# Two PSUM buffers for the layer-0 output product, a bias written by ScalarE, one transpose bank in the x phase, and a new split of the low parts

A Trainium2 kernel in raw Bass, reviewed for correctness before it was run.

## The reference

~~~python
import numpy as np
import jax
import jax.numpy as jnp
def _softmax(x, axis=-1):
    return jax.nn.softmax(x, axis=axis)
def _gelu(x):
    return jax.nn.gelu(x, approximate=True)
def _silu(x):
    return jax.nn.silu(x)
def _sigmoid(x):
    return jax.nn.sigmoid(x)
def _layernorm(x, axis=-1, eps=1e-05):
    m = jnp.mean(x, axis=axis, keepdims=True)
    v = jnp.var(x, axis=axis, keepdims=True)
    return (x - m) / jnp.sqrt(v + eps)
def _scatter_add(tgt, idx, src, axis=0):
    return tgt.at[idx].add(src)
def _segment_sum(src, seg, n):
    return jax.ops.segment_sum(src, seg, n)
kernel_name = 'mk_conv_seq_d2_conv_nhwc128_r2_6e53fd'
def setup_inputs(seed: int=0):
    np.random.seed(seed)
    _w = jnp.asarray
    def _rec_inputs():
        import jax
        import jax.numpy as jnp
        _gk = jax.random.key(seed)
        x = -0.000125 + 0.9999 * jax.random.normal(jax.random.fold_in(_gk, 1), (1, 256, 256, 64), jnp.float32)
        return x
    x = _rec_inputs()
    def _L0_conv_setup():
        import jax, jax.numpy as jnp
        import numpy as np
        C_Z = 64
        C_HID = 64
        def _layer_norm(x, w, b, eps=1e-05):
            mu = jnp.mean(x, axis=-1, keepdims=True)
            var = jnp.mean(jnp.square(x - mu), axis=-1, keepdims=True)
            return (x - mu) * jax.lax.rsqrt(var + eps) * w + b
        key = jax.random.key(seed)
        ks = jax.random.split(key, 8)
        B, N = (1, 256)
        z = jax.random.normal(ks[0], (B, N, N, C_Z), dtype=jnp.float32)
        mask = jnp.ones((B, N, N), dtype=jnp.float32)
        s = 0.02
        params = {'ln_w': jnp.ones((C_Z,), jnp.float32), 'ln_b': jnp.zeros((C_Z,), jnp.float32), 'W_ap': jax.random.normal(ks[1], (C_Z, C_HID), jnp.float32) * s, 'b_ap': jnp.zeros((C_HID,), jnp.float32), 'W_ag': jax.random.normal(ks[2], (C_Z, C_HID), jnp.float32) * s, 'b_ag': jnp.zeros((C_HID,), jnp.float32), 'W_bp': jax.random.normal(ks[3], (C_Z, C_HID), jnp.float32) * s, 'b_bp': jnp.zeros((C_HID,), jnp.float32), 'W_bg': jax.random.normal(ks[4], (C_Z, C_HID), jnp.float32) * s, 'b_bg': jnp.zeros((C_HID,), jnp.float32), 'W_z': jax.random.normal(ks[5], (C_HID, C_Z), jnp.float32) * s, 'b_z': jnp.zeros((C_Z,), jnp.float32)}
        return {'z': z, 'mask': mask, **params}
    _L0_conv_all = _L0_conv_setup()
    _L0_conv_in = {k: v for k, v in _L0_conv_all.items() if k in ('mask', 'ln_w', 'ln_b', 'W_ap', 'b_ap', 'W_ag', 'b_ag', 'W_bp', 'b_bp', 'W_bg', 'b_bg', 'W_z', 'b_z')}
    del _L0_conv_all
    def _L1_conv_setup():
        import jax, jax.numpy as jnp
        import numpy as np
        EPS = 1e-05
        def _layernorm(x, w, b):
            m = jnp.mean(x, axis=-1, keepdims=True)
            v = jnp.mean(jnp.square(x - m), axis=-1, keepdims=True)
            return (x - m) * jax.lax.rsqrt(v + EPS) * w + b
        key = jax.random.key(seed)
        ks = jax.random.split(key, 8)
        N, S, Z, E = (1, 256, 64, 64)
        scale = 0.02
        return {'pair_repr': jax.random.normal(ks[0], (N, S, S, Z), dtype=jnp.float32), 'ln1_w': jnp.ones((Z,), jnp.float32), 'ln1_b': jnp.zeros((Z,), jnp.float32), 'left1': jax.random.normal(ks[1], (Z, E), jnp.float32) * scale, 'left2': jax.random.normal(ks[2], (Z, E), jnp.float32) * scale, 'right1': jax.random.normal(ks[3], (Z, E), jnp.float32) * scale, 'right2': jax.random.normal(ks[4], (Z, E), jnp.float32) * scale, 'ln2_w': jnp.ones((E,), jnp.float32), 'ln2_b': jnp.zeros((E,), jnp.float32), 'out_w': jax.random.normal(ks[5], (E, Z), jnp.float32) * scale, 'gate': jax.random.normal(ks[6], (Z, Z), jnp.float32) * scale}
    _L1_conv_all = _L1_conv_setup()
    _L1_conv_in = {k: v for k, v in _L1_conv_all.items() if k in ('ln1_w', 'ln1_b', 'left1', 'left2', 'right1', 'right2', 'ln2_w', 'ln2_b', 'out_w', 'gate')}
    del _L1_conv_all
    return {'x': x, 'L0_conv_mask': _L0_conv_in['mask'], 'L0_conv_ln_w': _L0_conv_in['ln_w'], 'L0_conv_ln_b': _L0_conv_in['ln_b'], 'L0_conv_W_ap': _L0_conv_in['W_ap'], 'L0_conv_b_ap': _L0_conv_in['b_ap'], 'L0_conv_W_ag': _L0_conv_in['W_ag'], 'L0_conv_b_ag': _L0_conv_in['b_ag'], 'L0_conv_W_bp': _L0_conv_in['W_bp'], 'L0_conv_b_bp': _L0_conv_in['b_bp'], 'L0_conv_W_bg': _L0_conv_in['W_bg'], 'L0_conv_b_bg': _L0_conv_in['b_bg'], 'L0_conv_W_z': _L0_conv_in['W_z'], 'L0_conv_b_z': _L0_conv_in['b_z'], 'L1_conv_ln1_w': _L1_conv_in['ln1_w'], 'L1_conv_ln1_b': _L1_conv_in['ln1_b'], 'L1_conv_left1': _L1_conv_in['left1'], 'L1_conv_left2': _L1_conv_in['left2'], 'L1_conv_right1': _L1_conv_in['right1'], 'L1_conv_right2': _L1_conv_in['right2'], 'L1_conv_ln2_w': _L1_conv_in['ln2_w'], 'L1_conv_ln2_b': _L1_conv_in['ln2_b'], 'L1_conv_out_w': _L1_conv_in['out_w'], 'L1_conv_gate': _L1_conv_in['gate']}
def reference(x, L0_conv_mask, L0_conv_ln_w, L0_conv_ln_b, L0_conv_W_ap, L0_conv_b_ap, L0_conv_W_ag, L0_conv_b_ag, L0_conv_W_bp, L0_conv_b_bp, L0_conv_W_bg, L0_conv_b_bg, L0_conv_W_z, L0_conv_b_z, L1_conv_ln1_w, L1_conv_ln1_b, L1_conv_left1, L1_conv_left2, L1_conv_right1, L1_conv_right2, L1_conv_ln2_w, L1_conv_ln2_b, L1_conv_out_w, L1_conv_gate):
    import jax
    import jax.numpy as jnp
    def _L0_conv_ref(z, mask, ln_w, ln_b, W_ap, b_ap, W_ag, b_ag, W_bp, b_bp, W_bg, b_bg, W_z, b_z):
        import jax, jax.numpy as jnp
        import numpy as np
        C_Z = 64
        C_HID = 64
        def _layer_norm(x, w, b, eps=1e-05):
            mu = jnp.mean(x, axis=-1, keepdims=True)
            var = jnp.mean(jnp.square(x - mu), axis=-1, keepdims=True)
            return (x - mu) * jax.lax.rsqrt(var + eps) * w + b
        z_norm = _layer_norm(z, ln_w, ln_b)
        m = mask[..., None]
        a = (z_norm @ W_ap + b_ap) * jax.nn.sigmoid(z_norm @ W_ag + b_ag) * m
        b = (z_norm @ W_bp + b_bp) * jax.nn.sigmoid(z_norm @ W_bg + b_bg) * m
        out = jnp.einsum('bikc,bkjc->bijc', a, b)
        return z + (out @ W_z + b_z)
    def _L1_conv_ref(pair_repr, ln1_w, ln1_b, left1, left2, right1, right2, ln2_w, ln2_b, out_w, gate):
        import jax, jax.numpy as jnp
        import numpy as np
        EPS = 1e-05
        def _layernorm(x, w, b):
            m = jnp.mean(x, axis=-1, keepdims=True)
            v = jnp.mean(jnp.square(x - m), axis=-1, keepdims=True)
            return (x - m) * jax.lax.rsqrt(v + EPS) * w + b
        residual = pair_repr
        x = _layernorm(pair_repr, ln1_w, ln1_b)
        left = jax.nn.sigmoid(x @ left1) * (x @ left2)
        right = jax.nn.sigmoid(x @ right1) * (x @ right2)
        p = jnp.einsum('nsre,nkre->nske', left, right)
        p = _layernorm(p, ln2_w, ln2_b)
        g = jax.nn.sigmoid(jnp.einsum('nsrz,zy->nsry', x, gate))
        q = jnp.einsum('nrse,ez->nsrz', p, out_w) * g
        return residual + q
    def _gn(v, G=32, eps=1e-05):
        B_, H_, W_, C_ = v.shape
        g = v.reshape(B_, H_, W_, G, C_ // G)
        m = jnp.mean(g, axis=(1, 2, 4), keepdims=True)
        s = jnp.var(g, axis=(1, 2, 4), keepdims=True)
        return ((g - m) / jnp.sqrt(s + eps)).reshape(v.shape)
    def _ln_c(v, eps=1e-06):
        m = jnp.mean(v, axis=-1, keepdims=True)
        s = jnp.var(v, axis=-1, keepdims=True)
        return (v - m) / jnp.sqrt(s + eps)
    def _ln_t(v, eps=1e-05):
        m = jnp.mean(v, axis=-1, keepdims=True)
        s = jnp.var(v, axis=-1, keepdims=True)
        return (v - m) / jnp.sqrt(s + eps)
    def _to_tokens(v):
        B_, H_, W_, C_ = v.shape
        return v.reshape(B_, H_ * W_, C_)
    def _from_tokens(t, like):
        return t.reshape(like.shape)
    x = _L0_conv_ref(x, L0_conv_mask, L0_conv_ln_w, L0_conv_ln_b, L0_conv_W_ap, L0_conv_b_ap, L0_conv_W_ag, L0_conv_b_ag, L0_conv_W_bp, L0_conv_b_bp, L0_conv_W_bg, L0_conv_b_bg, L0_conv_W_z, L0_conv_b_z)
    x = _L1_conv_ref(x, L1_conv_ln1_w, L1_conv_ln1_b, L1_conv_left1, L1_conv_left2, L1_conv_right1, L1_conv_right2, L1_conv_ln2_w, L1_conv_ln2_b, L1_conv_out_w, L1_conv_gate)
    return x
_drawn_inputs = setup_inputs
def setup_inputs(seed=0):
    import zlib
    import numpy as np
    out = dict(_drawn_inputs(seed))
    spreads = {'L0_conv_ln_w': (1.0, 0.6),
     'L0_conv_ln_b': (0.0, 0.313),
     'L0_conv_b_ap': (0.0, 0.1),
     'L0_conv_b_ag': (0.0, 2.0),
     'L0_conv_b_bp': (0.0, 0.1),
     'L0_conv_b_bg': (0.0, 0.8),
     'L0_conv_b_z': (0.0, 0.1),
     'L1_conv_ln1_w': (1.0, 0.6),
     'L1_conv_ln1_b': (0.0, 0.291),
     'L1_conv_ln2_w': (1.0, 0.6),
     'L1_conv_ln2_b': (0.0, 0.8)}
    factors = {'L0_conv_W_ag': 8.0,
     'L0_conv_W_bg': 8.0,
     'L1_conv_left1': 8.0,
     'L1_conv_right1': 8.0,
     'L1_conv_gate': 8.0}
    for name, (base, spread) in spreads.items():
        noise = np.random.default_rng([zlib.crc32(name.encode()), seed]).standard_normal(out[name].shape)
        drawn = base * np.exp(spread * noise) if base else spread * noise
        out[name] = jnp.asarray(drawn.astype(out[name].dtype))
    for name, factor in factors.items():
        out[name] = (out[name] * factor).astype(out[name].dtype)
    return out
~~~

## The kernel before

This version passed the check below.

Parts that the change does not touch are left out, as marked.

~~~python
from contextlib import ExitStack
import concourse.bass as bass
from concourse import mybir
F32 = mybir.dt.float32
BF16 = mybir.dt.bfloat16
ALU = mybir.AluOpType
ACT = mybir.ActivationFunctionType
P = 128
C = 64
N = 256
HALVES = N // P
EPS = 1e-5
ROOT_C = C ** 0.5
NEWTON = -0.375 ** 0.5
GUESS = 520673632.0
I32 = mybir.dt.int32
COLS = 8
STEPS = P // COLS
GRP = 16
GROUPS = P // GRP
CHUNKS = HALVES * GROUPS
CG = 8
GROUPS_C = C // CG
RING = 4
CHUNK_RING = 4
STAGED = 4
START = 4
def after(n):
    return START + 1 + n
QUADRANTS = [("z", 0, 0), ("z", 1, 0), ("z", 0, 1), ("z", 1, 1),
             ("x", 0, 0), ("x", 1, 0), ("x", 1, 1), ("x", 0, 1),
             ("p", 1, 1), ("p", 1, 0), ("p", 0, 0), ("p", 0, 1)]
X_BASE, P_BASE, LAST_BASE, M_END = 4 * STEPS, 8 * STEPS, 11 * STEPS, 12 * STEPS
# ... lines 34 to 48 left out
DIRECT = 2 * CHUNKS
K_END = 8 * CHUNKS
LOAD_OF = {}
# ... lines 52 to 58 left out
FIRST_OF = {}
LAST_OF = {}
# ... lines 61 to 63 left out
NEEDS = [2 * CHUNKS, 3 * CHUNKS, 4 * CHUNKS, 4 * CHUNKS, 6 * CHUNKS, 7 * CHUNKS, 8 * CHUNKS, 8 * CHUNKS]
RESTORED = {3: "lhs", 7: "rhs"}
UNITS = 2 * GROUPS_C
Z_LAGS = dict(load=-2, stats=0, centre=1, norm=2, high=2, low=3, turn_x=3, xt=4,
              col=4, store=5, project=4, gates=5, make=6)
X_LAGS = dict(turn=0, turn_out=0, mix=1, load=1, add=2, keep=3, stats=3, root=3, centre=4,
              norm=4, high=4, low=5, turn_x=6, xt=6, store=7, project=0, gates=0, make=1)
P_LAGS = dict(stats=0, root=0, centre=0, norm=1, turn=1, turn_out=2, mix=2, spread=-1,
              gate=1, gate_out=3, scale=3, load=3, residual=4, store=5, gate_load=-3, project=0, gates=1, make=1)
LATE_Z_LAGS = dict(Z_LAGS, turn_x=4, xt=5, col=5, store=6)
LAGS = {
# ... lines 75 to 129 left out
Z_HALF, Z_LATE = 52, 56
OTHERS_AT = 5
ACT_LOADS = 3
OTHERS_GAP = 3
OTHERS_DONE = OTHERS_AT + 4 * OTHERS_GAP
TICKS = schedule()
T_END = len(TICKS)
# ... lines 137 to 148 left out
DUE_STEPS, DUE_HALVES, TICK_OF = due_stages()
# ... lines 150 to 160 left out
POOL_MASKS = 3 * C // 4
MASK_FIRST = 22
def pool_masks_at(t):
    return range(max(0, t - MASK_FIRST), min(POOL_MASKS, t - MASK_FIRST + 1))
VECTOR_MASKS = {0: ("lhs", 1, 2), 1: ("lhs", 0, 2), 2: ("rhs", 0, 2)}
# ... lines 166 to 175 left out
def source_of(n):
    layer, _, kind, half, _, other = chunk_of(FIRST_OF[n])
    rh, ch = (half, other) if kind == "row" else (other, half)
    return QUADRANTS.index(("z" if layer == 0 else "x", rh, ch))
def load_tick(n):
    stored = TICK_OF[("store", "step", STEPS * (source_of(n) + 1) - 1)]
# ... lines 182 to 185 left out
LOADS_AT = {}
for _n in sorted(FIRST_OF):
    LOADS_AT.setdefault(load_tick(_n), []).append(_n)
def count_groups():
    groups, before = 0, {}
    for _, _, halves, unit, _ in TICKS:
        for h in halves:
            before[h] = groups
        if unit and unit[1] % 2:
            groups += 1
    return before
GROUPS_BEFORE = count_groups()
def first_after_contraction(h):
    return GROUPS_BEFORE[h] != GROUPS_BEFORE.get(h - 2, 0)
def centre_on_pool(m):
    return m < P_BASE or m >= LAST_BASE
def by_newton(m):
    return m < X_BASE or m >= LAST_BASE
def newton_pair(m):
    return m // 2 if m < X_BASE else (m - LAST_BASE + X_BASE) // 2
def steps_of_pair(pair):
    m = 2 * pair
    return (m, m + 1) if m < X_BASE else (m - X_BASE + LAST_BASE, m - X_BASE + LAST_BASE + 1)
def low_on_pool(m):
    return m < X_BASE and m % 2 == 1 or X_BASE + 3 * STEPS <= m < P_BASE
LOWERED = [sum(low_on_pool(n) == low_on_pool(m) for n in range(m + 1)) for m in range(P_BASE)]
CENTRED = []
for _m in range(M_END):
    CENTRED.append(sum(centre_on_pool(n) == centre_on_pool(_m) for n in range(_m + 1)))
def triangle_layers(nc, x, mask, ln_w, ln_b, W_ap, b_ap, W_ag, b_ag, W_bp, b_bp, W_bg, b_bg,
                    W_z, b_z, ln1_w, ln1_b, left1, left2, right1, right2, ln2_w, ln2_b, out_w,
                    gate, out):
    x3, out3 = x[0], out[0]
    xt_dram = [nc.dram_tensor(f"xt{n}", [HALVES, P, GROUPS, N, GRP], BF16).ap() for n in range(2)]
    xcol_dram = nc.dram_tensor("xcol", [HALVES, P, P, P], BF16).ap()
    x1_dram = nc.dram_tensor("x1", [N, N, C], F32).ap()
    spill_dram = [nc.dram_tensor(f"spill{n}", [P, HALVES, C, P], F32).ap() for n in range(2)]
    with ExitStack() as ctx:
        def sb(name, shape, dt=F32):
            return ctx.enter_context(nc.sbuf_tensor(name, shape, dt))
        def sem(name):
            return ctx.enter_context(nc.semaphore(name))
        operand = {"lhs": sb("lhs", [P, HALVES, C, P]), "rhs": sb("rhs", [P, HALVES, C, P])}
        quad = sb("quad", [P, P, C])
        lhs_0 = operand["lhs"][:, 0].rearrange("p c j -> p (c j)")
        quad_0 = quad[:, :, :].rearrange("p j c -> p (j c)")
        def quadrant(q):
# ... lines 233 to 236 left out
            return (quad_0 if q < 4 else lhs_0).rearrange("p (j c) -> p j c", c=C)
        def operand_of(layer, op, kh):
            if layer == 1 and op == "lhs" and kh == 0:
                return quad_0.rearrange("p (c j) -> p c j", j=P)
            return operand[op][:, kh]
        chunk = sb("chunk", [P, CHUNK_RING, P * GRP], BF16)
        staged = sb("staged", [P, STAGED - 1, P * COLS], BF16)
        sig = sb("sig", [P, 2, C, COLS])
        masks = sb("masks", [P, 2, HALVES, N])
        mask_kj, mask_ki = masks[:, 0], masks[:, 1]
        xin = sb("xin", [P, RING, COLS, C])
        xc = sb("xc", [P, 2, COLS, C])
        split = sb("split", [P, 2, COLS, 2, C], BF16)
        gt = split[:, :, :, :, :].bitcast(F32).rearrange("p b t a c -> p b t (a c)")
        xt = sb("xt", [P, 2, GROUPS, GRP, GRP], BF16)
        gchunk = xt[:, 0].rearrange("p g j r -> p (g j r)")
        gspread = [xt[:, 1].rearrange("p g j r -> p (g j r)"),
                   masks[:, :, :, :].rearrange("p a h n -> p (a h n)").bitcast(BF16)]
        opair = sb("opair", [P, COLS // 2, P])
        stats = sb("stats", [P, 4, COLS, 3])
        rstd = sb("rstd", [P, 2, COLS])
        guess, square = sb("guess", [P, 2, COLS]), sb("square", [P, 2, COLS])
        var = sb("var", [P, 2, COLS])
        ident = sb("ident", [P, P])
        ident_b = sb("ident_b", [P, P], BF16)
        ones_b = sb("ones_b", [P, P], BF16)
        w_both = sb("w_both", [P, 2, 2, 2 * C], BF16)
        w_lhs = [sb("w_lhs0", [P, 2, 2 * C], BF16), w_both[:, :, 0]]
        w_rhs = [sb("w_rhs0", [P, 2, 2 * C], BF16), w_both[:, :, 1]]
        w_gate = sb("w_gate", [P, 2, C], BF16)
        w_out = [sb(f"w_out{n}", [P, P]) for n in range(2)]
        w_pairs = sb("w_pairs", [P, P])
        bz_rows = sb("bz_rows", [P, C], BF16)
        ln2 = sb("ln2", [P, 2])
        c_eps = sb("c_eps", [P, COLS])
        minus_half = sb("minus_half", [P, COLS])
        banks = [ctx.enter_context(nc.psum_tensor(f"bank{n}", [P, 2, 512], F32)) for n in range(2)]
        ps_t = ctx.enter_context(nc.psum_tensor("ps_t", [P, COLS // 2, P], F32))
        ps_w = ctx.enter_context(nc.psum_tensor("ps_w", [P, COLS, C], F32))
        newton_p = ps_w[:, 0:2, :].rearrange("p a c -> p (a c)")[:, 0:8 * COLS].rearrange(
            "p (n s t) -> p n s t", n=4, s=2)
        newton_b = banks[0][:, 0, 0:8 * COLS].rearrange("p (n s t) -> p n s t", n=4, s=2)
        ps_x = ctx.enter_context(nc.psum_tensor("ps_x", [P, 2, COLS, P], BF16))
        ps_g = [ps_x[:, n].bitcast(F32).rearrange("p t c -> p (t c)").rearrange(
            "p (t c) -> p t c", c=C) for n in range(2)]
        first_loaded, loaded = sem("first_loaded"), sem("loaded")
        zeroed = sem("zeroed")
        idents, basics = sem("idents"), sem("basics")
        prep_p, prep_a, prep_pe = sem("prep_p"), sem("prep_a"), sem("prep_pe")
        scaled_a, kept_a, masks_turned = sem("scaled_a"), sem("kept_a"), sem("masks_turned")
        ready = sem("ready")
        x_landed = [sem(f"x_landed{n}") for n in range(RING)]
        x_stored = [sem(f"x_stored{n}") for n in range(RING)]
        chunk_landed = [sem(f"chunk_landed{n}") for n in range(CHUNK_RING)]
        gchunk_landed = [sem(f"gchunk_landed{n}") for n in range(2)]
        gate_spread = sem("gate_spread")
        xt_stored = [sem(f"xt_stored{n}") for n in range(2)]
        col_done = sem("col_done")
        col_stored = [sem(f"col_stored{n}") for n in range(4)]
        spilled = [[sem(f"spilled{n}{kh}") for kh in range(HALVES)] for n in range(2)]
        restored = [sem(f"restored{n}") for n in range(GROUPS_C)]
        stats_done, var_done, rooted = sem("stats_done"), sem("var_done"), sem("rooted")
        newton, rooted_z = sem("newton"), sem("rooted_z")
        centred_v, centred_p = sem("centred_v"), sem("centred_p")
        normed, high_done = sem("normed"), sem("high_done")
        low_v, low_p = sem("low_v"), sem("low_p")
        x_turned, xt_done = sem("x_turned"), sem("xt_done")
        projected, gated, made = sem("projected"), sem("gated"), sem("made")
        masked_p, masked_v = sem("masked_p"), sem("masked_v")
        contracted, quad_done = sem("contracted"), sem("quad_done")
        turned, turned_out = sem("turned"), sem("turned_out")
        mixed, added = sem("mixed"), sem("added")
        gate_mm, gate_sig, scaled, summed = (sem("gate_mm"), sem("gate_sig"), sem("scaled"),
                                             sem("summed"))
        def low_by(m):
            if m < 0:
                return low_v, START
            return low_p if low_on_pool(m) else low_v, START + LOWERED[m]
        def centred_by(m):
            if m < 0:
                return centred_v, START
            return centred_p if centre_on_pool(m) else centred_v, START + CENTRED[m]
        def newton_of(pair):
            return newton_p if 2 * pair < X_BASE else newton_b
        normed_p = ps_t[:, :, :].rearrange("p n (a c) -> p (n a) c", c=C)
        NORMED_P = OTHERS_DONE + 2
        def normed_of(m):
            if NORMED_P <= m < X_BASE and not low_on_pool(m):
                return normed_p
            return xc[:, m % 2]
# ... lines 327 to 331 left out
        at = [0]
        def temp(rows, width):
            at[0] += width
            assert at[0] <= P * C
# ... lines 336 to 340 left out
        OWN_STAGED = Z_LATE
# ... lines 342 to 347 left out
        sets = [
            (w_lhs[0], W_ag, W_ap, b_ag, b_ap, 0), (w_rhs[0], W_bg, W_bp, b_bg, b_bp, 0),
            (w_lhs[1], right1, right2, None, None, 1), (w_rhs[1], left1, left2, None, None, 1),
            (w_gate, gate, None, None, None, 1),
        ]
        raw = [temp(C, C if s[2] is None else 2 * C) for s in sets]
        scaled_w = [temp(C, C if s[2] is None else 2 * C) for s in sets]
        bias_row = [temp(1, 2 * C) if s[3] is not None else None for s in sets]
        norm_w = [temp(C, 1) for _ in range(2)]
        norm_b = [temp(C, 1) for _ in range(2)]
        fold = temp(C, P)
        put_bias = [temp(C, P) for _ in range(2)]
        bz = temp(P, C)
        bz_rest = [temp(P, C) for _ in range(2)]
        bz_part = [temp(P, C // 2).bitcast(BF16) for _ in range(3)]
        prep_ps = [ps_t[:, 0], banks[0][:, 1, 0:2 * C], ps_t[:, 1], ps_t[:, 2], ps_t[:, 3]]
        PAIRED = X_BASE + 2 * STEPS + 1
        opair_2 = masks[:, 0].rearrange("p h n -> p (h n)").rearrange("p (n k) -> p n k", k=P)
        def opair_of(m):
            return opair_2 if PAIRED <= m < P_BASE and m % 2 else opair[:, :, :]
        def pairs_of_buffers(m):
            return 2 if PAIRED <= m < P_BASE else 1
        def gchunk_of(w):
            return gchunk if w < CHUNKS else chunk[:, w % 2]
        def column(v):
# ... lines 373 to 375 left out
        def set_loads(n):
            dst, wg, wv, bg, bv, layer = sets[n]
            todo = [(raw[n][:, 0:C], wg)]
            if wv is not None:
# ... lines 380 to 386 left out
        FIRST_SET, OTHER_SETS = 1, (0, 2, 3, 4)
# ... lines 388 to 391 left out
        for n, v in enumerate((ln2_w, ln2_b)):
            act_loads += [(ln2[h * C:(h + 1) * C, n:n + 1], column(v)) for h in range(2)]
        act_loads.append((bz, row(b_z).broadcast_to([P, C])))
        loads_diag = [(w_out[n][h * C:(h + 1) * C, h * C:(h + 1) * C], w)
                      for n, w in enumerate((W_z, out_w)) for h in range(2)]
        loads_diag += [(w_pairs[h:P:2, h * C:(h + 1) * C], W_z) for h in range(2)]
        sp_loads, act_loads = act_loads[ACT_LOADS:], act_loads[:ACT_LOADS]
        FIRST_LOADED = 16 * len(first_loads)
        LOADED = 16 * (len(loads) + len(act_loads) + len(sp_loads) + len(loads_diag))
# ... lines 401 to 406 left out
        def _(sp):
            for s in x_stored:
                sp.sem_inc(s, 16)
            def load_x(m):
                kind, rh, ch, c0 = step(m)
                sp.wait_ge(*centred_by(m - RING))
                if m - RING >= X_BASE:
                    sp.wait_ge(x_stored[m % RING], 16 * ((m - RING - X_BASE) // RING + 2))
                if m == P_BASE:
                    for n in range(RING):
                        sp.wait_ge(x_stored[n], 16 * (4 * STEPS // RING + 1))
                src = x1_dram if kind == "p" else x3
                sp.dma_start(xin[:, m % RING], src[rh * P:(rh + 1) * P, ch * P + c0:ch * P + c0 + COLS, :]
                             ).then_inc(x_landed[m % RING], 16)
            def load_chunk(n):
                layer, _, kind, half, group, other = chunk_of(FIRST_OF[n])
# ... lines 423 to 454 left out
            def store_x(m):
                _, rh, ch, c0 = step(m)
                sp.wait_ge(added, after(m - X_BASE))
                sp.dma_start(x1_dram[rh * P:(rh + 1) * P, ch * P + c0:ch * P + c0 + COLS, :],
                             xin[:, m % RING]).then_inc(x_stored[m % RING], 16)
            def store_xt(m):
                kind, rh, ch, c0 = step(m)
                pair = m // 2
                sp.wait_ge(xt_done, after(m))
                sp.dma_start(xt_dram[kind == "x"][rh, :, :, ch * P + c0 - COLS:ch * P + c0 + COLS, :],
                             xt[:, pair % 2]).then_inc(xt_stored[pair % 2], 16)
            def store_cols(m):
                _, rh, _, c0 = step(m)
                sp.wait_ge(col_done, after(m))
                sp.dma_start(xcol_dram[rh, :, c0:c0 + COLS, :],
                             col_buffer(m).rearrange("p (j r) -> p j r", r=P)
                             ).then_inc(col_stored[m % 4], 16)
            def store_out(m):
                _, rh, ch, c0 = step(m)
                sp.wait_ge(summed, after(m - P_BASE))
                sp.dma_start(out3[rh * P:(rh + 1) * P, ch * P + c0:ch * P + c0 + COLS, :],
                             xin[:, m % RING]).then_inc(x_stored[m % RING], 16)
            def spill(layer, kh, part):
                if layer == 0:
                    if kh == 0:
# ... lines 480 to 485 left out
                sp.dma_start(spill_dram[layer][:, kh, cs, :],
                             operand["lhs" if layer == 0 else "rhs"][:, kh, cs, :]
                             ).then_inc(spilled[layer][kh], 16)
            def restore(layer, group):
                q = 2 if layer == 0 else 6
                if group == 0:
                    for kh in range(HALVES):
                        sp.wait_ge(spilled[layer][kh], 16 * 4)
                sp.wait_ge(contracted, after(GROUPS_C * q + group))
                cs = slice(CG * group, CG * (group + 1))
                sp.dma_start(operand["lhs" if layer == 0 else "rhs"][:, :, cs, :],
                             spill_dram[layer][:, :, cs, :]).then_inc(restored[group], 16)
            for m in range(RING):
                load_x(m)
# ... lines 500 to 529 left out
            for n in range(RING):
                sp.wait_ge(x_stored[n], 16 * (1 + 8 * STEPS // RING))
        @block.gpsimd
        def _(pool):
# ... lines 534 to 584 left out
            def root(m):
                if m - 2 >= X_BASE:
                    pool.wait_ge(normed, after(m - 2))
                pool.wait_ge(stats_done, after(m))
                g.tensor_tensor(var[:, m % 2], stats[:, m % 4, :, 2], c_eps[:, :], ALU.add).then_inc(var_done, 1)
                pool.wait_ge(var_done, after(m - X_BASE))
                g.tensor_tensor(rstd[:, m % 2], var[:, m % 2], minus_half[:, :], ALU.pow
# ... lines 592 to 614 left out
            def add_residual(m):
                pool.wait_ge(scaled, after(m - P_BASE))
                pool.wait_ge(x_landed[m % RING], 16 * (m // RING + 1))
                g.tensor_tensor(xin[:, m % RING], xin[:, m % RING], gt[:, m % 2], ALU.add
                                ).then_inc(summed, 1)
# ... lines 620 to 636 left out
        def _(act):
# ... lines 638 to 647 left out
            def prepare_first():
                act.wait_ge(prep_p, 1)
                act.wait_ge(first_loaded, FIRST_LOADED)
                a.activation(put_bias[0][:, 0:1], norm_b[0], ACT.Copy)
                a.activation(scaled_w[FIRST_SET], raw[FIRST_SET], ACT.Copy, scale=norm_w[0]).then_inc(prep_a, 1)
            def keep_first():
                act.wait_ge(prep_pe, 1)
                a.activation(sets[FIRST_SET][0][:, 0, :], prep_ps[FIRST_SET], ACT.Copy).then_inc(prep_a, 1)
            def prepare_other(i):
                n = OTHER_SETS[i]
                if i == 0:
                    act.wait_ge(loaded, LOADED)
                    a.activation(put_bias[1][:, 0:1], norm_b[1], ACT.Copy)
                    a.activation(ln2[:, 0:1], ln2[:, 0:1], ACT.Copy, scale=ROOT_C)
                a.activation(scaled_w[n], raw[n], ACT.Copy, scale=norm_w[sets[n][5]]).then_inc(scaled_a, 1)
            def keep_other(i):
                n = OTHER_SETS[i]
                act.wait_ge(prep_pe, 2 + i)
                w = C if sets[n][2] is None else 2 * C
                a.activation(sets[n][0][:, 0, :], prep_ps[n][:, 0:w], ACT.Copy).then_inc(kept_a, 1)
            def keep_masks():
                act.wait_ge(prep_pe, 2 + len(OTHER_SETS))
                a.activation(mask_ki[:, 0, :], ps_t[:, 0:2, :].rearrange("p a b -> p (a b)"), ACT.Copy)
                a.activation(mask_ki[:, 1, :], ps_t[:, 2:4, :].rearrange("p a b -> p (a b)"), ACT.Copy
                             ).then_inc(masks_turned, 1)
            def gates(h):
# ... lines 674 to 676 left out
                if together(h):
                    v = banks[s][:, :, :].rearrange("p b (t o c) -> p o c (b t)", o=2, c=2 * C)
                    a.activation(sig_both(s), v[:, :, 0:C, :], ACT.Sigmoid).then_inc(gated, 1)
                    return
                v = banks[s][:, :, :].rearrange("p b (t c) -> p c (b t)", c=2 * C)
                a.activation(sig[:, s], v[:, 0:C, :], ACT.Sigmoid).then_inc(gated, 1)
            def high(m):
                h = m % 2
                act.wait_ge(normed, after(m))
                act.wait_ge(x_turned, after(m - 2))
                a.activation(split[:, h, :, 0, 1:], normed_of(m)[:, :, 1:], ACT.Copy
                             ).then_inc(high_done, 1)
            def turn_out(m):
                o = m - X_BASE
                act.wait_ge(turned, after(o))
                act.wait_ge(mixed, after(o - pairs_of_buffers(m)))
                if o == 0:
                    act.wait_ge(col_stored[OWN_STAGED % 4], 16 * STEPS // 2)
                if m == PAIRED:
                    act.wait_ge(masked_v, 3 * UNITS)
                if m < P_BASE:
                    a.activation(opair_of(m), ps_t[:, :, :], ACT.Copy).then_inc(turned_out, 1)
                else:
                    a.activation(opair_of(m), ps_t[:, :, :], ACT.Identity, scale=ln2[:, 0:1],
                                 bias=ln2[:, 1:2]).then_inc(turned_out, 1)
            def xt_out(m):
                h, pair, q, c0 = m % 2, m // 2, m // STEPS, step(m)[3]
                n = (rows_through(m) - 1) // 2
                act.wait_ge(x_turned, after(m))
                if m == 2 * STEPS:
                    act.wait_ge(ready, 1 + len(OTHER_SETS))
                if q in resident:
                    dst = resident[q][:, :, c0:c0 + COLS, :]
                else:
                    dst = xt[:, pair % 2, :, COLS * h:COLS * (h + 1), :]
                    if n >= 2:
                        act.wait_ge(xt_stored[pair % 2], 16 * (n // 2))
                a.activation(dst.rearrange("p g j r -> p j g r"),
                             ps_x[:, h].rearrange("p j (g r) -> p j g r", r=GRP), ACT.Copy
                             ).then_inc(xt_done, 1)
            def col_out(m):
                act.wait_ge(x_turned, after(m))
                if m >= OWN_STAGED:
                    if m - STAGED >= OWN_STAGED:
                        act.wait_ge(col_stored[m % 4], 16 * ((m - STAGED - 2 * STEPS) // 4 + 1))
                elif m - 4 >= 2 * STEPS:
                    act.wait_ge(col_stored[m % 4], 16 * ((m - 4 - 2 * STEPS) // 4 + 1))
                else:
                    act.wait_ge(projected, after(m - 4))
                a.activation(col_buffer(m).rearrange("p (j r) -> p j r", r=P), ps_x[:, m % 2], ACT.Copy
                             ).then_inc(col_done, 1)
            def gate_out(m):
                n, h = m - P_BASE, m % 2
# ... lines 730 to 734 left out
            def spread_gate(m):
# ... lines 736 to 738 left out
                if w == 1:
                    act.wait_ge(mixed, after(4 * STEPS - 1))
                a.activation(by_vector(gspread[w % 2]), by_group(gchunk_of(w)), ACT.Copy).then_inc(gate_spread, 1)
            def fill_quadrant(e):
                q, n = e // GROUPS_C, e % GROUPS_C
                if q == 4 and n == 0:
                    act.wait_ge(turned, after(4 * STEPS - 1))
                if q in (5, 6) and n == 0:
                    act.wait_ge(*centred_by(P_BASE + (q - 4) * STEPS - 1))
                    act.wait_ge(*centred_by(P_BASE + (q - 4) * STEPS - 2))
# ... lines 749 to 753 left out
                else:
                    dst = quadrant(7)[:, :, n] if q == 7 else quadrant(q)[:, :, n * CG:(n + 1) * CG]
                    src = src.rearrange("p c j -> p j c")
                a.activation(dst, src, ACT.Copy).then_inc(quad_done, 1)
            for t in range(T_END):
                unit = unit_at(t - 1)
                if unit and unit[1] % 2 and unit[0] in VECTOR_MASKS:
                    fill_quadrant(GROUPS_C * unit[0] + unit[1] // 2)
                for m in due("xt", t):
# ... lines 763 to 766 left out
                for m in due("gate_out", t):
                    gate_out(m)
                if unit and unit[1] % 2 and unit[0] not in VECTOR_MASKS:
                    fill_quadrant(GROUPS_C * unit[0] + unit[1] // 2)
                for m in due("col", t):
# ... lines 772 to 778 left out
                if t == 2:
                    keep_first()
                for i in range(len(OTHER_SETS)):
                    if t == OTHERS_AT + OTHERS_GAP * i:
                        prepare_other(i)
                    if t == OTHERS_AT + OTHERS_GAP * i + 2:
                        keep_other(i)
                if t == OTHERS_DONE + 2:
                    keep_masks()
                for m in due("turn_out", t):
                    if m < LAST_BASE:
                        turn_out(m)
                for m in due("spread", t):
                    if m % 2 == 0:
                        spread_gate(m)
        @block.vector
        def _(dve):
            v = nc.vector
            for s in (stats_done, rooted_z, centred_v, normed, low_v, made, added, scaled):
                dve.sem_inc(s, START)
            for h in range(2):
                v.memset(split[:, h, :, 0, 0:1], 1.0)
                v.memset(split[:, h, :, 1, 0:1], 0.0)
            dve.wait_ge(idents, 3)
            v.tensor_copy(ident_b[:, :], ident[:, :]).then_inc(basics, 1)
# ... lines 804 to 815 left out
            def make(h):
                layer, op, kind, half, group, other = chunk_of(h // 2)
                s = h % 2
                if first_after_contraction(h):
# ... lines 820 to 850 left out
            def statistics(m):
# ... lines 852 to 858 left out
                if kind == "z":
                    dve.wait_ge(x_landed[m % RING], 16 * (m // RING + 1))
                if kind == "x":
                    dve.wait_ge(added, after(m - X_BASE))
                if kind == "p":
                    dve.wait_ge(quad_done, after(GROUPS_C * (5 + (m - P_BASE) // STEPS) - 1))
# ... lines 865 to 876 left out
            def root(pair, n):
# ... lines 878 to 880 left out
                if n == 0:
# ... lines 882 to 885 left out
                    v.tensor_scalar(minus_var, stats[:, 2 * (pair % 2):2 * (pair % 2) + 2, :, 2],
                                    C * EPS, NEWTON, ALU.add, ALU.mult).then_inc(newton, 1)
                if n == 1:
                    dve.wait_ge(newton, count + 1)
# ... lines 890 to 900 left out
                if n == 5:
                    dve.wait_ge(newton, count + 5)
                    v.scalar_tensor_tensor(term, term, -1.25 / NEWTON, square[:, :, :], ALU.add, ALU.mult
                                           ).then_inc(newton, 1)
                if n == 6:
                    dve.wait_ge(newton, count + 6)
                    v.scalar_tensor_tensor(guess[:, :, :], term, 1.875, guess[:, :, :], ALU.add, ALU.mult
                                           ).then_inc(newton, 1)
                if n == 8:
# ... lines 910 to 912 left out
                if n == 9:
                    dve.wait_ge(newton, count + 9)
                    dve.wait_ge(normed, after(steps_of_pair(pair)[0] - 3))
                    v.scalar_tensor_tensor(result, term, 1.5, guess[:, :, :], ALU.add, ALU.mult
                                           ).then_inc(rooted_z, 1)
            def root_in_gap():
                if unfinished:
                    pair, n = unfinished.pop()
                    root(pair, n)
                    if n < 9:
                        unfinished.append((pair, n + 1))
            def add(m):
                dve.wait_ge(mixed, after(m - X_BASE))
                dve.wait_ge(x_landed[m % RING], 16 * (m // RING + 1))
                v.tensor_tensor(xin[:, m % RING], xin[:, m % RING], ps_w[:, :, :], ALU.add
                                ).then_inc(added, 1)
            def centre(m):
                kind, _, _, c0 = step(m)
                h = m % 2
                if m - 2 >= P_BASE:
                    dve.wait_ge(turned, after(m - X_BASE - 2))
                else:
                    dve.wait_ge(*low_by(m - 2))
                dve.wait_ge(stats_done, after(m))
                src, lo = (quadrant(4)[:, c0:c0 + COLS], 0) if kind == "p" else (xin[:, m % RING], 1)
                v.tensor_tensor(xc[:, h, :, lo:], src[:, :, lo:],
                                stats[:, m % 4, :, 1:2].broadcast_to([P, COLS, C - lo]),
                                ALU.subtract).then_inc(centred_v, 1)
            def normalise(m):
# ... lines 942 to 946 left out
                v.tensor_tensor(normed_of(m)[:, :, lo:], xc[:, h, :, lo:],
                                root_of(m).unsqueeze(2).broadcast_to([P, COLS, C - lo]),
                                ALU.mult).then_inc(normed, 1)
            def low(m):
# ... lines 951 to 954 left out
            def scale(m):
                n, h = m - P_BASE, m % 2
                dve.wait_ge(gate_sig, after(n))
                dve.wait_ge(mixed, after(m - X_BASE))
                v.tensor_tensor(gt[:, h], ps_w[:, :, :], gt[:, h], ALU.mult).then_inc(scaled, 1)
            for t in range(T_END):
                halves = due_halves("make", t)
# ... lines 962 to 1020 left out
        def _(pe):
# ... lines 1022 to 1052 left out
            def project(h):
# ... lines 1054 to 1059 left out
                if k < CHUNKS:
                    pe.wait_ge(col_done, after(h))
                    buf = chunk[:, k % 2]
                elif k < DIRECT:
                    pe.wait_ge(xt_done, after(STEPS * (2 * other + 1) - 1))
                    buf = resident[2 * other]
                else:
# ... lines 1067 to 1095 left out
            def contract(q, u):
# ... lines 1097 to 1108 left out
                for n in range(CG // 2 * part, CG // 2 * (part + 1)):
                    c = u // 2 * CG + n
                    for kh in range(HALVES):
                        last = mm(bank[:, n], operand_of(q // 4, "lhs", kh)[:, c, :], operand["rhs"][:, kh, c, :],
                                  start=kh == 0, stop=kh == HALVES - 1)
                if part == 1:
                    last.then_inc(contracted, 1)
            def turn(m):
# ... lines 1117 to 1123 left out
                        src = quadrant(0)[:, c0:c0 + COLS].rearrange("p (a b) c -> p a (b c)", b=2)
                    else:
                        src = quadrant(3)[:, :, :, c0 // 2:c0 // 2 + COLS // 2].rearrange("p c b n -> p n (c b)")
                else:
                    pe.wait_ge(normed, after(m))
                    src = xc[:, m % 2].rearrange("p (a b) c -> p a (b c)", b=2)
                for n in range(COLS // 2):
                    last = nc.tensor.transpose(ps_t[:, n, :], src[:, n], ident[:, :])
                last.then_inc(turned, 1)
            def mix(m):
                o = m - X_BASE
                pe.wait_ge(turned_out, after(o))
                pe.wait_ge(added, after(min(o - 1, 4 * STEPS - 1)))
                if m < P_BASE:
                    if o == 0:
                        pe.wait_ge(normed, after(X_BASE - 1))
                    layer, w = 0, w_out[0] if o < 3 * STEPS else w_pairs
                    mm(ps_w[:, :, :], ones_b[:, :],
                       bz_rows[:, :].unsqueeze(1).broadcast_to([P, COLS, C]), start=True, stop=True)
                else:
                    layer, w = 1, w_out[1]
                    pe.wait_ge(scaled, after(m - P_BASE - 1))
                for n in range(COLS // 2):
                    last = mm(ps_w[:, 2 * n:2 * n + 2, :], opair_of(m)[:, n, :], w[:, :],
                              start=layer == 1, stop=True,
                              skip_group_check=layer == 0)
                last.then_inc(mixed, 1)
            def turn_x(m):
                h = m % 2
                pe.wait_ge(*low_by(m))
                pe.wait_ge(xt_done, after(m - 2))
                pe.wait_ge(col_done, after(min(m - 2, X_BASE - 1)))
                for n in range(COLS):
                    last = nc.tensor.transpose(ps_x[:, h, n, :],
                                               split[:, h, n].rearrange("p a c -> p (a c)"),
                                               ident_b[:, :])
                last.then_inc(x_turned, 1)
            def gate_product(m):
                n, h = m - P_BASE, m % 2
                if n < 2:
                    pe.wait_ge(xt_done, after(P_BASE - 1))
                pe.wait_ge(gate_spread, after(n // 2))
                pe.wait_ge(gate_sig, after(n - 2))
                for c in range(COLS):
                    x_vec = gspread[(n // 2) % 2].rearrange("p (j r) -> p j r", r=P)[:, COLS * h + c, :]
                    mm(ps_g[h][:, c, :], x_vec, w_gate[:, 0, :], start=True, stop=False)
                    last = mm(ps_g[h][:, c, :], x_vec, w_gate[:, 1, :], start=False, stop=True)
                last.then_inc(gate_mm, 1)
            for t in range(T_END):
                unit = unit_at(t)
                if unit and unit[0] in VECTOR_MASKS:
                    contract(*unit)
                for m in due("turn_x", t):
                    turn_x(m)
                for m in due("gate", t):
                    gate_product(m)
                if unit and unit[0] not in VECTOR_MASKS:
                    contract(*unit)
                for h in due_halves("project", t):
                    project(h)
                for m in due("turn", t, "x"):
                    turn(m)
                for m in due("mix", t):
                    mix(m)
                for m in due("turn", t, "p"):
                    turn(m)
# ... lines 1190 to 1196 left out
_INS = ['x', 'L0_conv_mask', 'L0_conv_ln_w', 'L0_conv_ln_b', 'L0_conv_W_ap', 'L0_conv_b_ap',
# ... lines 1198 to 1201 left out
_OUTS = [((1, 256, 256, 64), 'float32')]
def kernel(**inputs):
# ... lines 1204 to 1209 left out
    for name in _INS:
        a = _np.ascontiguousarray(inputs[name])
        arrays[f"in_{name}_dram"] = a
        args.append(nc.dram_tensor(f"in_{name}_dram", a.shape, _mybir.dt.from_np(a.dtype), kind="ExternalInput").ap())
    for i, (shape, dtype) in enumerate(_OUTS):
        dt = _mybir.dt.from_np(_np.dtype(dtype))
        args.append(nc.dram_tensor(f"out_{i}_dram", shape, dt, kind="ExternalOutput").ap())
# ... lines 1217 to 1221 left out
~~~

## The change

In the x phase the output product alternates between `ps_w` and the second bank of `ps_x`, so the product of one step can run while VectorE still adds the previous one. From the third x step on, ScalarE puts `b_z` into the accumulator instead of a ones-matrix matmul, and the product accumulates onto it. The x-phase transposes use only the first bank of `ps_x`, and `bz` gets its own SBUF tensor so that it outlives the preparation area. Odd x steps also move their low-part subtraction to GpSimd to relieve VectorE.

~~~diff
--- before.py
+++ after.py
@@ -206,9 +206,9 @@
 def steps_of_pair(pair):
     m = 2 * pair
     return (m, m + 1) if m < X_BASE else (m - X_BASE + LAST_BASE, m - X_BASE + LAST_BASE + 1)
 def low_on_pool(m):
-    return m < X_BASE and m % 2 == 1 or X_BASE + 3 * STEPS <= m < P_BASE
+    return m < X_BASE and m % 2 == 1 or X_BASE <= m < P_BASE and (m % 2 == 1 or m >= X_BASE + 3 * STEPS)
 LOWERED = [sum(low_on_pool(n) == low_on_pool(m) for n in range(m + 1)) for m in range(P_BASE)]
 CENTRED = []
 for _m in range(M_END):
     CENTRED.append(sum(centre_on_pool(n) == centre_on_pool(_m) for n in range(_m + 1)))
@@ -278,8 +278,13 @@
         newton_b = banks[0][:, 0, 0:8 * COLS].rearrange("p (n s t) -> p n s t", n=4, s=2)
         ps_x = ctx.enter_context(nc.psum_tensor("ps_x", [P, 2, COLS, P], BF16))
         ps_g = [ps_x[:, n].bitcast(F32).rearrange("p t c -> p (t c)").rearrange(
             "p (t c) -> p t c", c=C) for n in range(2)]
+        ps_w2 = ps_x[:, 1].bitcast(F32).rearrange("p t c -> p (t c)").rearrange("p (t c) -> p t c", c=C)
+        def mixed_in(m):
+            return ps_w2 if m < P_BASE and m % 2 else ps_w[:, :, :]
+        def place_of_x(m):
+            return m % 2 if m < X_BASE else 0
         first_loaded, loaded = sem("first_loaded"), sem("loaded")
         zeroed = sem("zeroed")
         idents, basics = sem("idents"), sem("basics")
         prep_p, prep_a, prep_pe = sem("prep_p"), sem("prep_a"), sem("prep_pe")
@@ -304,9 +309,9 @@
         projected, gated, made = sem("projected"), sem("gated"), sem("made")
         masked_p, masked_v = sem("masked_p"), sem("masked_v")
         contracted, quad_done = sem("contracted"), sem("quad_done")
         turned, turned_out = sem("turned"), sem("turned_out")
-        mixed, added = sem("mixed"), sem("added")
+        mixed, added, biased = sem("mixed"), sem("added"), sem("biased")
         gate_mm, gate_sig, scaled, summed = (sem("gate_mm"), sem("gate_sig"), sem("scaled"),
                                              sem("summed"))
         def low_by(m):
             if m < 0:
@@ -356,9 +361,9 @@
         norm_w = [temp(C, 1) for _ in range(2)]
         norm_b = [temp(C, 1) for _ in range(2)]
         fold = temp(C, P)
         put_bias = [temp(C, P) for _ in range(2)]
-        bz = temp(P, C)
+        bz = sb("bz", [P, C])[:, :]
         bz_rest = [temp(P, C) for _ in range(2)]
         bz_part = [temp(P, C // 2).bitcast(BF16) for _ in range(3)]
         prep_ps = [ps_t[:, 0], banks[0][:, 1, 0:2 * C], ps_t[:, 1], ps_t[:, 2], ps_t[:, 3]]
         PAIRED = X_BASE + 2 * STEPS + 1
@@ -685,8 +690,11 @@
                 act.wait_ge(normed, after(m))
                 act.wait_ge(x_turned, after(m - 2))
                 a.activation(split[:, h, :, 0, 1:], normed_of(m)[:, :, 1:], ACT.Copy
                              ).then_inc(high_done, 1)
+            def put_bias_of(m):
+                act.wait_ge(added, after(m - X_BASE - 2))
+                a.activation(mixed_in(m), bz.unsqueeze(1).broadcast_to([P, COLS, C]), ACT.Copy).then_inc(biased, 1)
             def turn_out(m):
                 o = m - X_BASE
                 act.wait_ge(turned, after(o))
                 act.wait_ge(mixed, after(o - pairs_of_buffers(m)))
@@ -711,9 +719,9 @@
                     dst = xt[:, pair % 2, :, COLS * h:COLS * (h + 1), :]
                     if n >= 2:
                         act.wait_ge(xt_stored[pair % 2], 16 * (n // 2))
                 a.activation(dst.rearrange("p g j r -> p j g r"),
-                             ps_x[:, h].rearrange("p j (g r) -> p j g r", r=GRP), ACT.Copy
+                             ps_x[:, place_of_x(m)].rearrange("p j (g r) -> p j g r", r=GRP), ACT.Copy
                              ).then_inc(xt_done, 1)
             def col_out(m):
                 act.wait_ge(x_turned, after(m))
                 if m >= OWN_STAGED:
@@ -787,8 +795,11 @@
                     keep_masks()
                 for m in due("turn_out", t):
                     if m < LAST_BASE:
                         turn_out(m)
+                for m in due("mix", t, "x"):
+                    if X_BASE + 1 <= m < P_BASE - 1:
+                        put_bias_of(m + 1)
                 for m in due("spread", t):
                     if m % 2 == 0:
                         spread_gate(m)
         @block.vector
@@ -923,9 +934,9 @@
                         unfinished.append((pair, n + 1))
             def add(m):
                 dve.wait_ge(mixed, after(m - X_BASE))
                 dve.wait_ge(x_landed[m % RING], 16 * (m // RING + 1))
-                v.tensor_tensor(xin[:, m % RING], xin[:, m % RING], ps_w[:, :, :], ALU.add
+                v.tensor_tensor(xin[:, m % RING], xin[:, m % RING], mixed_in(m), ALU.add
                                 ).then_inc(added, 1)
             def centre(m):
                 kind, _, _, c0 = step(m)
                 h = m % 2
@@ -1132,37 +1143,44 @@
                 last.then_inc(turned, 1)
             def mix(m):
                 o = m - X_BASE
                 pe.wait_ge(turned_out, after(o))
-                pe.wait_ge(added, after(min(o - 1, 4 * STEPS - 1)))
+                pe.wait_ge(added, after(o - 2 if m < P_BASE else 4 * STEPS - 1))
                 if m < P_BASE:
+                    layer, w = 0, w_out[0] if o < 3 * STEPS else w_pairs
                     if o == 0:
                         pe.wait_ge(normed, after(X_BASE - 1))
-                    layer, w = 0, w_out[0] if o < 3 * STEPS else w_pairs
-                    mm(ps_w[:, :, :], ones_b[:, :],
-                       bz_rows[:, :].unsqueeze(1).broadcast_to([P, COLS, C]), start=True, stop=True)
+                    if o == 1:
+                        pe.wait_ge(xt_done, after(X_BASE - 1))
+                        pe.wait_ge(col_done, after(X_BASE - 1))
+                    if o < 2:
+                        mm(mixed_in(m), ones_b[:, :],
+                           bz_rows[:, :].unsqueeze(1).broadcast_to([P, COLS, C]), start=True, stop=True)
+                    else:
+                        pe.wait_ge(biased, o - 1)
                 else:
                     layer, w = 1, w_out[1]
                     pe.wait_ge(scaled, after(m - P_BASE - 1))
                 for n in range(COLS // 2):
-                    last = mm(ps_w[:, 2 * n:2 * n + 2, :], opair_of(m)[:, n, :], w[:, :],
+                    last = mm(mixed_in(m)[:, 2 * n:2 * n + 2, :], opair_of(m)[:, n, :], w[:, :],
                               start=layer == 1, stop=True,
                               skip_group_check=layer == 0)
                 last.then_inc(mixed, 1)
             def turn_x(m):
                 h = m % 2
                 pe.wait_ge(*low_by(m))
-                pe.wait_ge(xt_done, after(m - 2))
-                pe.wait_ge(col_done, after(min(m - 2, X_BASE - 1)))
+                pe.wait_ge(xt_done, after(m - 2 if m < X_BASE else m - 1))
+                pe.wait_ge(col_done, after(m - 2 if m < X_BASE else X_BASE - 1))
                 for n in range(COLS):
-                    last = nc.tensor.transpose(ps_x[:, h, n, :],
+                    last = nc.tensor.transpose(ps_x[:, place_of_x(m), n, :],
                                                split[:, h, n].rearrange("p a c -> p (a c)"),
                                                ident_b[:, :])
                 last.then_inc(x_turned, 1)
             def gate_product(m):
                 n, h = m - P_BASE, m % 2
                 if n < 2:
                     pe.wait_ge(xt_done, after(P_BASE - 1))
+                    pe.wait_ge(added, after(4 * STEPS - 1))
                 pe.wait_ge(gate_spread, after(n // 2))
                 pe.wait_ge(gate_sig, after(n - 2))
                 for c in range(COLS):
                     x_vec = gspread[(n // 2) % 2].rearrange("p (j r) -> p j r", r=P)[:, COLS * h + c, :]
~~~

## The check

The check is the build for the chip, then a run in the instruction-level simulator with its race detector on. The run must end, and the outputs must be finite and agree with the reference within bounds. The ways it can end:

A. it passes
B. a data race: two accesses to the same memory (SBUF, PSUM or DRAM) that nothing orders, a PSUM bank conflict among them
C. a semaphore race: a wait that different increments can meet, or an increment or clear that is not ordered with a wait and can change what the wait sees
D. deadlock or hang: instructions wait on each other for ever, whether the build finds the cycle, the simulator stops, or the run times out
E. NaN or inf turns up in an output or on the way
F. wrong values: finite, but they differ from the reference by more than the check allows
G. a read of memory that was never written or still holds another tile's data, or an access out of bounds
H. the build refuses the kernel: no space, an operand or instruction that the hardware rules do not allow, or a check of the builder such as low-precision accumulation
I. the chip stops the program with an error

## The review, before the run

**Accumulating onto a ScalarE write.** This is the boldest step. The Trainium skill's PSUM page says ScalarE writes neither set nor clear the written bits, and a matmul without the start flag adds where the bit is set.
- For `o < 2`, `mm(mixed_in(m), ones_b...)` with `start=True` covers all 512 fp32 columns of each of the two banks, so every bit is set.
- Later x products use `start=layer == 1`, which is False, so nothing clears the bits again.
- `turn_x` for x steps writes only `ps_x[:, 0]`. `ps_x` is 2 × 8 × 128 × 2 B, two whole banks, so its clears do not reach `ps_w2`.
- The seed is therefore added at every `o >= 2`.

**Order on each buffer.**
- ScalarE writes after `act.wait_ge(added, after(m - X_BASE - 2))`, the last reader of that buffer.
- PE waits `biased >= o - 1`, and VectorE waits `mixed`. Each bank has one user at a time, so there is no bank conflict.

**Counts.** `put_bias_of(m + 1)` runs for m from X_BASE+1 to P_BASE-2, giving 62 increments for o = 2..63. The wait for o = 2 is 1 and for o = 63 is 62. `added` starts at 4; o = 0 and 1 wait for 3 and 4, which are met at once.

**Entry to and exit from the shared bank.**
- z step 63 uses `ps_x[:, 1]`. The o = 1 product waits for `xt_done` and `col_done` of X_BASE-1.
- `newton_p` in `ps_w` is covered by the kept wait on `normed` at o = 0.
- On leaving, `gate_product` writes `ps_g[1]`, the same bytes, and now waits `added` for o = 63. P products in `ps_w` wait for the same value.

**Single transpose bank.** `turn_x(m)` waits `xt_done` of m-1, and `xt_out` reads through the same `place_of_x`. With lags turn_x = 6 and xt = 6, the awaited copy belongs to an earlier tick. `split` keeps its parity and its existing guards.

**Deadlock between queues.**
- At the tick of mix(m), ScalarE runs `turn_out` and then `put_bias_of(m + 1)`, which waits for add(m-1). At one step per tick that add is in the same VectorE tick.
- That add needs mix(m-1), one tick earlier. In the visible ScalarE loop only `spread_gate` follows the bias in a tick, and VectorE does not read its result.
- mix(m) needs a bias issued at the tick of mix(m-1). No cycle appears.
- Two x steps in one tick would lock up, but the old `turned_out`/`mixed` chain would have locked up too.

**Least trusted place.** This is the o = 1 wait for step 63.
- With late lags (xt and col at 5), ScalarE reaches those copies at T63+5. At T(x0)+2 it can already sit in `turn_out` of the third x step, which waits for this very product.
- It needs T(x0) >= T63+3. The schedule is not visible.
- x0 needs all 16 contraction units of the first quadrant filled, and those need 64 halves. The z steps are indexed to finish during or before that, so the margin is probably several ticks.

**Low parts.**
- `low_by` and `LOWERED` derive from the same predicate. Odd steps on GpSimd with even ones on VectorE is already the z pattern.
- At the p boundary, steps P_BASE-2 and P_BASE-1 stay on GpSimd as before.

**Source of the bias.**
- `bz` holds `b_z` on all 128 partitions and is loaded under `loaded`. ScalarE waited for that in `prepare_other(0)`, and the read is long after.
- The old temp area assertion is only relaxed by the move. Visible SBUF is about 226,900 B per partition before, plus 256, under 229,376.

**Numerics and types.** The fp32 copy of `b_z` replaces three bf16 parts, which is at least as exact. The PSUM writes are 4-byte, and the bitcast view equals `ps_g[1]`, which matmuls already target.

Chances: A 77%, B 4%, C 1%, D 10%, E 1%, F 4%, G 1%, H 2%, I 0%.
Forecast: A.

## The result

The version passed the check. It also gave the right result on a Trainium2 chip.

## Which parts matter

Each of these was run through the same check:

- the change without its part at lines 1136 to 1147 (from `pe.wait_ge(added, after(min(o - 1, 4 * STEPS - 1)))`) of the kernel before: failed with a data race ("PsumBankConflict: PSUM bank conflict (core 0): PE WRITE(ps_w) and the earlier Activation WRITE(ps_w) both use PSUM bank 5, partitions 0-31, and nothing orders them: the earlier instruction is Activation instruction #299 and engine PE is only synchronized with Activation instructions through #298. Two engines may not access one 2048-byte PSUM bank within the same 32-partition quadrant at the same time, reads included and whether or not their bytes overlap (here partitions 0-127 on Activation and 0-127 on PE): the bank is one single-ported RAM per partitio")
- the change without its part at lines 1154 to 1165 (from `pe.wait_ge(xt_done, after(m - 2))`) of the kernel before: failed with a data race ("PsumBankConflict: PSUM bank conflict (core 0): DVE READ(ps_x) and the earlier PE WRITE(ps_x) both use PSUM bank 7, partitions 0-31, and nothing orders them: the earlier instruction is PE instruction #1974 and engine DVE is only synchronized with PE instructions through #1966. Two engines may not access one 2048-byte PSUM bank within the same 32-partition quadrant at the same time, reads included and whether or not their bytes overlap (here partitions 0-127 on PE and 0-127 on DVE): the bank is one single-ported RAM per partition and the hardware does not ")

## Why

**The accumulator seed.** From o = 2 on, ScalarE writes `bz` into the buffer and the product adds to it, because `start=layer == 1` is False in layer 0. This needs every written bit of both buffers to be set already.
- The only x steps with a ones-matrix product are o = 0 and o = 1. `mm(mixed_in(m), ones_b[:, :], ...` with `start=True` covers 8 × 64 = 512 fp32 columns, a whole bank: `ps_w` for o = 0 and `ps_w2` for o = 1.
- No later x product in `mix` carries a start flag, and `place_of_x` keeps the x transposes in `ps_x[:, 0]`, so the bits stay set.
- Limiting the ones product to `o < 1` would have left the odd buffer with whatever bits the z transposes left. That is not run.

**Bias against product.** Within one buffer the chain is `add(o - 2)`, then the bias, then the product, then `add(o)`.
- ScalarE waits `act.wait_ge(added, after(m - X_BASE - 2))`, the last reader of that buffer.
- PE waits `pe.wait_ge(biased, o - 1)`.
- The bias for o = 2 to 63 gives 62 increments. The first wait asks for 1 and the last for 62.

The run without the new block in `mix` bears on this place. It kept the ones product and every output product in `ps_w` and had no `biased` wait. It failed with a bank conflict between "PE WRITE(ps_w)" and "the earlier Activation WRITE(ps_w)", with PE synchronized one ScalarE instruction short. This fits the code order: the bias follows `turn_out` in ScalarE's tick, so `turned_out` alone does not cover it.

**The second bank of `ps_x`.** The odd products now live where odd x transposes used to go.
- `turn_x` and `xt_out` both use `place_of_x(m)`, which is 0 from `X_BASE` on.
- Sharing one bank needs the wait for the previous step, `after(m - 2 if m < X_BASE else m - 1)`.

The run without the `turn_x` part put odd x transposes back into `ps_x[:, 1]`. It failed with "DVE READ(ps_x) and the earlier PE WRITE(ps_x)" in bank 7: `add` reading `ps_w2` against PE. That part also held the wait on m-1 and, by its line range, the new wait in `gate_product`. A version with the new placement and the old wait on m-2 is not run. By the code, PE could then overwrite bank 6 while ScalarE still copies the previous step.

**Entering and leaving the bank.** The o = 1 product waits for `xt_done` and `col_done` of X_BASE-1, the last z readers of `ps_x[:, 1]`. On the way out, `gate_product` writes `ps_g[1]`, the same bytes, one lag before the p-phase `mix` (gate=1, mix=2). It has its own `pe.wait_ge(added, after(4 * STEPS - 1))`. Whether that wait is needed is not shown: the kept wait on `xt_done` of P_BASE-1 seems to lie behind the same add already, since `statistics` of that step waits `added` and its transposes come later. No run removed either wait alone; by the line ranges, the first went with the `mix` part and the second with the `turn_x` part.

**GpSimd and PSUM.** GpSimd now does the low part of all odd x steps. `normed_of` returns the PSUM view only for `NORMED_P <= m < X_BASE and not low_on_pool(m)`, so x steps always read `xc` in SBUF. The counts in `LOWERED` come from the same predicate.

**What the evidence leaves open.** The passing run shows that the queues do not lock and that the values agree. The tick schedule is left out, so the margin between z step 63's copies and the third x step's `turn_out` is not known. Moving `bz` out of the preparation area was not undone in a run, so its necessity is not shown.

## On a chip

The version gave the right result on a Trainium2 chip, so the seeded accumulation works there in the reported run. What a simulator pass alone leaves open is whether the real written bits match: the Trainium skill's PSUM page says that ScalarE writes do not change them and that a transpose of 2-byte elements clears its bank's bits whatever its flag. The code meets this by keeping the x transposes out of `ps_w2`; the ordering rests on the semaphores and on the one race-checked run.

## The review in hindsight

The forecast was right, and its deciding steps were the two that the removal runs tested. It followed each buffer through "ScalarE writes after `act.wait_ge(added, after(m - X_BASE - 2))`" and "PE waits `biased >= o - 1`", and it showed that the transposes stay in the other bank. The runs without the `mix` and `turn_x` parts failed as bank conflicts in just those buffers.

It was also right to count the 62 bias increments and to see that `gate_product` writes the same bytes as `ps_w2`.

Its main worry, ScalarE stuck in the third x step's `turn_out` before it reached z step 63's copies, was worked out to a clear condition, T(x0) >= T63+3. It could go no further because the schedule is left out. The run ended, so the condition held or was not needed.

One small weakness is the space check. It compares about 226,900 B plus 256 with 229,376 without dealing with the lower usable figure given for SBUF after the DMA scratch. A firmer step would have been that the earlier version, already far above that lower figure, passed the build; only the extra 256 B then needed room.

## What to carry to other kernels

When a product accumulates onto data that ScalarE or VectorE wrote, find the matmul that set the written bits of every column in every quadrant the product writes, and check that nothing with a start flag, and no transpose, enters that bank afterwards; the rule is on the Trainium skill's PSUM page. When a PSUM bank gets a new tenant, list the last reader of the old one and the first writer of the next, and find a wait for each. Move all users of the old place together: leaving the transposes' part out of this change made a bank conflict. For a new writer, also look for a wait that covers its own completion, since a wait on an earlier instruction of the same engine did not cover the bias that came after it.
